# A change to a kernel

A Trainium2 kernel in raw Bass. Each change is traced through the code before it is run; then its result is given, and at the end why.

## The inputs

From the reference program:

~~~python
kernel_name = 'mk_xattn_ffn_d1_seqx_r4_3fc444'
~~~

The reference program's inputs, by name, type and shape:

~~~text
x: float32 [128, 128, 256]
ctx_1024: float32 [128, 128, 256]
L0_xattn_Wq: float32 [256, 256]
L0_xattn_Wk: float32 [256, 256]
L0_xattn_Wv: float32 [256, 256]
L0_xattn_lambda_q1: float32 [8]
L0_xattn_lambda_q2: float32 [8]
L0_xattn_lambda_k1: float32 [8]
L0_xattn_lambda_k2: float32 [8]
L0_ffn_gate_w: float32 [16, 256]
L0_ffn_w_gate: float32 [16, 256, 128]
L0_ffn_w_up: float32 [16, 256, 128]
L0_ffn_w_down: float32 [16, 128, 256]
L0_ffn_ws_gate: float32 [256, 128]
L0_ffn_ws_up: float32 [256, 128]
L0_ffn_ws_down: float32 [128, 256]
~~~

## The kernel

This version passes the check below. Parts that the changes do not touch are left out, as marked.

~~~python
from contextlib import ExitStack
import concourse.bass as bass
from concourse import mybir
ALU = mybir.AluOpType
ACT = mybir.ActivationFunctionType
AX = mybir.AxisListType
F32 = mybir.dt.float32
BF16 = mybir.dt.bfloat16
F32R = mybir.dt.float32r
U32 = mybir.dt.uint32
I32 = mybir.dt.int32
P = 128
HEADS = 16
SUB = 2 * HEADS
PARTS = 3
ROWS = 48
KROWS = ROWS + 2
CHUNK = 4
NCH = 2 * SUB // CHUNK
SLOT = 32
LAMBDA_INIT = 0.8
EPS = 1e-5
ROUTE_SCALE = 2.5
TOPK = 2
COMBINE_AT = (8, 13)
TURN_AT = (7, 12, 15)
class Step:
    def __init__(self, k, off, unroll=2):
        self.k, self.off, self.unroll = k, off, unroll
    def plus(self, n):
        return Step(self.k, self.off + n, self.unroll)
    def idx(self):
        return self.off if self.k is None else self.k * self.unroll + self.off
    def par(self):
        return self.off % 2
    def pair(self):
        return Step(self.k, self.off // 2, self.unroll // 2)
    def is_in(self, lo, hi):
        return self.k is not None or lo <= self.off < hi
def program(nc, x, ctxT, lq1, lk1, lq2, lk2, wqT, wkT, wvT, gate_wT, w_gu, w_dn, ws_gu, ws_dn, out):
    NB, _, D = x.shape
    NS = NB // 2
    T = NB * P
    E = gate_wT.shape[-1]
    NT = T // P + E
    E2 = TOPK * E
    REG = T + 2 * P
    N_FIRST = E // 2 * REG
    N_SECOND = (NT + E) * P
    DK = D // P
    SHH = SUB // 2
    DH = D // HEADS
    HALF = DH // 2
    SW = 2 * P
    HID = w_dn.shape[0]
    VW = 2 * HEADS * SLOT
    RW = 2 * D + 8
    C_POS, C_E, C_W, C_TOK = 2 * D, 2 * D + 2, 2 * D + 4, 2 * D + 6
    NOWHERE = 1 << 22
    RING = 16
# ... lines 61 to 63 left out
    stack_dram = nc.dram_tensor("stack_dram", (2, 2, 2 * PARTS, 2, 2, HALF, SHH, P), BF16, kind="Internal").ap()
    base_dram = nc.dram_tensor("base_dram", (N_FIRST, D), F32, kind="Internal").ap()
    rows_dram = nc.dram_tensor("rows_dram", (N_FIRST, RW - D), F32, kind="Internal").ap()
    rows2_dram = nc.dram_tensor("rows2_dram", (N_SECOND, RW), F32, kind="Internal").ap()
    out_rows = out.rearrange("b p d -> (b p) d")
    with ExitStack() as st:
        def sb(name, shape, dt=F32):
            return st.enter_context(nc.sbuf_tensor(name, shape, dt))
        def ps(name):
            return st.enter_context(nc.psum_tensor(name, [P, 512], F32))
        def sem(name):
            return st.enter_context(nc.semaphore(name))
# ... lines 76 to 88 left out
        def stack(n):
            return stacks.bitcast(BF16)[:, n * SHH * SW:(n + 1) * SHH * SW].rearrange("p (u j t) -> p u j t", u=2, j=SHH)
# ... lines 91 to 117 left out
        att = sb("att", [P, SHH // 2, DH])
        x2 = [sb(f"x2_{i}", [P, 2, D]) for i in range(2)]
        rowt = [sb(f"rowt{i}", [P, 2, RW]) for i in range(2)]
        h2T = sb("h2T", [P, DK, SW])
        sh_t = sb("sh_t", [P, SW])
        sh_g = sb("sh_g", [P, SW])
        sh_h = sb("sh_h", [P, SW])
        lam_in = sb("lam_in", [P, 4, HALF])
        lam_p = sb("lam_p", [P, 2, HALF])
        lam_s = sb("lam_s", [P, 2])
        lam_e = sb("lam_e", [P, 2])
        ident = sb("ident", [P, P])
        in_slot = sb("in_slot", [P, 1])
        lam_col = sb("lam_col", [P, 1])
        identb = sb("identb", [P, P], BF16)
        upper = sb("upper", [P, P], BF16)
        onesb = sb("onesb", [P, P], BF16)
        iota_e = sb("iota_e", [P, E])
        bs1 = sb("bs1", [P, 2, 6])
        mv1 = sb("mv1", [P, 2, 2])
        bs2 = sb("bs2", [P, 2, 6])
        mv2 = sb("mv2", [P, 2, 2])
        ez = sb("ez", [P, 2 * E, 2])
        ez1 = sb("ez1", [P, 2 * E])
        score = sb("score", [P, 2, E])
        top = sb("top", [P, 2, 8])
        topi = sb("topi", [P, 2, 8], U32)
        hot = sb("hot", [P, 2, TOPK, E], BF16)
        no_row = sb("no_row", [P, RW])
        base = sb("base", [P, 2, E2])
        pb = sb("pb", [P, 2, E2])
        hotp = sb("hotp", [P, 2, TOPK, E])
        posi = [sb(f"posi{i}", [P, 2], U32) for i in range(2)]
        first_pos = sb("first_pos", [P, E2])
        sign = sb("sign", [P, E2])
        count = sb("count", [P, E2])
        upto = sb("upto", [E2, E2])
        tiles_i = sb("tiles_i", [P, E2], I32)
        tiles_s = sb("tiles_s", [P, E2], I32)
        tiles_f = sb("tiles_f", [P, E2])
        turn_r = sb("turn_r", [P, E2])
        far_r = sb("far_r", [P, E2])
        stood = sb("stood", [E2, 3])
        tiles_n, turns, far = stood[:, 0:1], stood[:, 1:2], stood[:, 2:3]
        sums = [sb(f"sums{i}", [P, E]) for i in range(4)]
        delta = sb("delta", [P, E])
        near = [sb(f"near{i}", [P, E]) for i in range(2)]
        near_s = [sb(f"near_s{i}", [P, 1]) for i in range(2)]
        last_t = sb("last_t", [E2, 1])
        twice = sb("twice", [E2, 1])
        of_k = sb("of_k", [E2, TOPK])
        jump = sb("jump", [E2, 1])
        iota_t = sb("iota_t", [E2, NT])
        tile_row = sb("tile_row", [1, NT])
        past = sb("past", [E2, NT])
        expert_tab = sb("expert_tab", [1, TOPK * NT], I32)
        row_f = sb("row_f", [1, TOPK * NT])
        row_g = sb("row_g", [1, TOPK * NT])
        over = sb("over", [1, TOPK * NT])
        row_d = sb("row_d", [1, TOPK * NT])
        row_tab = sb("row_tab", [1, TOPK * NT], I32)
        pad_e = sb("pad_e", [1, E])
        pad_f = sb("pad_f", [1, E2])
        pad_tab = sb("pad_tab", [1, E2], I32)
        rows_T = [prob[i // 2][:, i % 2 * DK * P:(i % 2 + 1) * DK * P] for i in range(4)]
        gate = [prob[2][:, i * HID:(i + 1) * HID] for i in range(4)]
        hid = [prob[3][:, i * HID:(i + 1) * HID] for i in range(4)]
        hid_T = [v_sb[0][:, i * P:(i + 1) * P] for i in range(4)]
        d_w, d_x, d_c, d_we = sem("d_w"), sem("d_x"), sem("d_c"), sem("d_we")
        a_wh, v_wl, v_x, a_ch, g_cl = sem("a_wh"), sem("v_wl"), sem("v_x"), sem("a_ch"), sem("g_cl")
        d_res = [sem(f"d_res{i}") for i in range(2)]
        d_qw, d_kw = sem("d_qw"), sem("d_kw")
        d_stk = [[sem(f"d_stk{u}{h}") for h in range(2)] for u in range(2)]
        d_m = [sem(f"d_m{i}") for i in range(2)]
        d_scat = [sem(f"d_scat{i}") for i in range(2)]
        d_pad = sem("d_pad")
        d_row = [sem(f"d_row{i}") for i in range(RING)]
        d_eo = [sem(f"d_eo{i}") for i in range(RING)]
        v_tab, p_tab, v_row, v_pad, v_near = sem("v_tab"), sem("p_tab"), sem("v_row"), sem("v_pad"), sem("v_near")
        p_tp, a_tp = [sem("p_tp2"), sem("p_tp3")], [sem("a_tp2"), sem("a_tp3")]
        p_gu, a_gate = [sem("p_gu2"), sem("p_gu3")], [sem("a_gate2"), sem("a_gate3")]
        v_hid, p_hp = [sem("v_hid2"), sem("v_hid3")], [sem("p_hp2"), sem("p_hp3")]
        a_hT, p_eo = [sem("a_hT2"), sem("a_hT3")], [sem("p_eo2"), sem("p_eo3")]
        v_res = [sem("v_res2"), sem("v_res3")]
        g_ones, g_tok = sem("g_ones"), sem("g_tok")
        p_xT, p_v, p_q, p_k = sem("p_xT"), sem("p_v"), sem("p_q"), sem("p_k")
        p_hT, p_lg, p_pf, p_mT = sem("p_hT"), sem("p_lg"), sem("p_pf"), sem("p_mT")
        p_st, p_pv, p_mx, p_o, a_o = sem("p_st"), sem("p_pv"), sem("p_mx"), sem("p_o"), sem("a_o")
        p_su, p_sd = sem("p_su"), sem("p_sd")
        a_x, a_v, a_q, a_sh, a_dn = sem("a_x"), sem("a_v"), sem("a_q"), sem("a_sh"), sem("a_dn")
        a_k, a_n1, a_n2 = sem("a_k"), sem("a_n1"), sem("a_n2")
        a_h, a_e, a_mT, a_exp, a_lam = sem("a_h"), sem("a_e"), sem("a_mT"), sem("a_exp"), sem("a_lam")
        v_q, v_red, v_mx, v_s1, v_s2 = sem("v_q"), sem("v_red"), sem("v_mx"), sem("v_s1"), sem("v_s2")
        v_mxa, v_ps, v_zero, v_sg, v_sh = sem("v_mxa"), sem("v_ps"), sem("v_zero"), sem("v_sg"), sem("v_sh")
        v_bs, v_rl, v_cb, v_b1, v_b2, v_lam = sem("v_bs"), sem("v_rl"), sem("v_cb"), sem("v_b1"), sem("v_b2"), sem("v_lam")
        v_rt, v_hot, v_pf, v_pos, v_w = sem("v_rt"), sem("v_hot"), sem("v_pf"), sem("v_pos"), sem("v_w")
        g_set, a_qb, g_qs, g_kr, a_kb, g_ks = (sem("g_set"), sem("a_qb"), sem("g_qs"), sem("g_kr"), sem("a_kb"),
                                               sem("g_ks"))
        g_mxa, g_mx = sem("g_mxa"), sem("g_mx")
        g_att, g_x2, g_r1, g_r2, g_nb1, g_nb2 = (sem("g_att"), sem("g_x2"), sem("g_r1"), sem("g_r2"), sem("g_nb1"),
                                                 sem("g_nb2"))
        g_base, g_ve1, g_ve2 = sem("g_base"), sem("g_ve1"), sem("g_ve2")
        passed = sem("passed")
        SETUP = 34
        N_W = 10
        N_SPLIT = 3
        Q_RUNS, K_RUNS = ((0, 0, 3), (3, 0, 2), (5, 0, 1)), ((0, 0, 2), (2, 0, 2), (4, 0, 1), (5, 2, 1))
        PW_Q, PW_K = len(Q_RUNS) * 16, len(K_RUNS) * 16
        STK = 2 * 16
        MR = 2 * 16
        SCAT = 4 * 16
        ROW = (2 * 16, 16)
        BEFORE = (0, 2 * 16 * NT // RING)
        TAB_COUNT, TAB_TILES, TAB_PAST = 3, 7, 22
        RT = 10
        first, lo, hi, end = -4, 4, NS - 6, NS + 2
        def wait(eng, sem, inc, s, j=0, last=None, plain=False):
            if s.k is None:
                v = inc * s.off + j
                if last is not None:
                    v = min(v, inc * last)
                if v > 0:
                    eng.wait_ge(sem, v)
            else:
                eng.wait_ge(sem, s.k * (s.unroll * inc) + (inc * s.off + j))
                if plain or eng.engine in (mybir.EngineType.SP, mybir.EngineType.Pool):
                    eng.sem_inc(passed, 1)
        def wait_par(eng, sems, inc, s, before=0):
            ring = len(sems)
            v = inc * (s.off // ring + 1) + before
            if s.k is None:
                if v > 0:
                    eng.wait_ge(sems[s.off % ring], v)
            else:
                eng.wait_ge(sems[s.off % ring], s.k * (inc * s.unroll // ring) + v)
                if eng.engine in (mybir.EngineType.SP, mybir.EngineType.Pool):
                    eng.sem_inc(passed, 1)
        def pipeline(eng, body, first, lo, hi, end, unroll):
            for it in range(first, lo):
                body(Step(None, it))
            with eng.Fori(0, (hi - lo) // unroll) as k:
                for off in range(unroll):
                    body(Step(k, lo + off, unroll))
            for it in range(hi, end):
                body(Step(None, it))
        def steps(eng, body):
            pipeline(eng, body, first, lo, hi, end, 2)
        NT_HI = 16 + (NT - 23) // 16 * 16
        def tiles(eng, body):
            pipeline(eng, body, -8, 16, NT_HI, NT + 2, 16)
        def load(eng, entry, most):
            return nc.values_load(entry, engines=(eng.engine,), min_val=0, max_val=most,
                                  skip_runtime_bounds_check_because="VectorE clamps the tables' entries")
        def pad_rows(eng, i):
            eng.wait_ge(v_pad, 1)
            for e in range(E if i else 0):
                r = load(eng, pad_tab[0:1, e:e + 1], N_FIRST - P)
                eng.dma_start(rows_dram[bass.ds(r, P), :], no_row[:, D:RW]).then_inc(d_pad, 16)
                eng.dma_start(base_dram[bass.ds(r, P), :], no_row[:, 0:D]).then_inc(d_pad, 16)
            for e in range(E, E if i else E2):
                r = load(eng, pad_tab[0:1, e:e + 1], N_SECOND - P)
                eng.dma_start(rows2_dram[bass.ds(r, P), :], no_row[:, :]).then_inc(d_pad, 16)
        def rnd(ap):
            return ap.bitcast(F32R)
        split_w = [(w_in[:, n, :, :], w_hi[:, n, :, :], w_lo[:, n, :, :]) for n in range(3)]
        block = st.enter_context(nc.Block())
        @block.sync
        def _(sp):
            sp.dma_start(x_in[:, :, :], x_g[0]).then_inc(d_x, 16)
            sp.dma_start(c_in[:, :, :], ctxT[0]).then_inc(d_c, 16)
            for n, src in enumerate((wqT, wkT, wvT)):
                sp.dma_start(w_in[:, n, :, :], src).then_inc(d_w, 16)
            sp.dma_start(gw_sb[:, :, :], gate_wT).then_inc(d_w, 16)
            sp.dma_start(ws_gu_sb[:, :, :], ws_gu).then_inc(d_w, 16)
            sp.dma_start(ws_dn_sb[:, :], ws_dn).then_inc(d_w, 16)
            for n, src in enumerate((lq1, lq2, lk1, lk2)):
                sp.dma_start(lam_in[:, n, :], src.partition_broadcast(P)).then_inc(d_w, 16)
            def put_parts(s, n, part, landed):
                for u in range(2):
                    for h in range(2):
                        wait(sp, d_stk[u][h], STK, s, -STK)
                for r, first, m in (Q_RUNS, K_RUNS)[n]:
                    sp.dma_start(stack_dram[s.par(), n, r:r + m].rearrange("r h u d j t -> (d j) (r h u) t"),
                                 part[:, first:first + m, :].rearrange("p r (v t) -> p (r v) t", t=P)).then_inc(landed, 16)
            def load_stacks(s, u, h):
                p = s.par()
                for n, buf in ((0, q_st[p]), (1, k_st[p])):
                    sp.dma_start(buf[64 * h:64 * h + ROWS, u, :, :].rearrange("p j t -> p (j t)"),
                                 stack_dram[p, n, :, h, u].rearrange("r d j t -> r d (j t)")).then_inc(d_stk[u][h], 16)
            def put_max(s, u):
                wait(sp, a_mT, 2, s, u + 1)
                for h in range(2):
                    row = 64 * h + ROWS
                    sp.dma_start(q_st[s.par()][row:row + 2, u, :, :],
                                 mxT[u][2 * SHH * h:2 * SHH * (h + 1), :]).then_inc(d_m[u], 16)
            def step(it):
                b, n2, xs = it.plus(1), it.plus(2), it.plus(4)
                p = it.par()
                if b.is_in(0, NS):
                    wait(sp, p_st, NCH, it)
                    load_stacks(b, 1, 1)
                if it.is_in(0, NS):
                    put_max(it, 1)
                if b.is_in(0, NS):
                    load_stacks(b, 1, 0)
                if n2.is_in(0, NS):
                    wait(sp, g_qs, 1, n2, 1)
                    put_parts(n2, 0, qp, d_qw)
                    wait(sp, g_ks, 1, n2, 1)
                    put_parts(n2, 1, kp, d_kw)
                if xs.is_in(1, NS):
                    wait(sp, g_cl, 1, xs)
                    sp.dma_start(c_in[:, :, :],
                                 ctxT[bass.ds(xs.idx(), 1)].rearrange("g p k t -> (g p) k t")).then_inc(d_c, 16)
                if n2.is_in(0, NS):
                    wait(sp, p_st, NCH, it, NCH // 2)
                    wait(sp, p_mx, NCH, b, NCH // 2)
                    wait(sp, d_qw, PW_Q, n2, PW_Q)
                    wait(sp, d_kw, PW_K, n2, PW_K)
                    if n2.k is None and n2.off < 2:
                        sp.wait_ge(g_ones, n2.off + 1)
                    load_stacks(n2, 0, 1)
                    load_stacks(n2, 0, 0)
                if b.is_in(0, NS):
                    put_max(b, 0)
                if b.is_in(0, NS):
                    wait(sp, g_x2, 4, it, 0)
                    sp.dma_start(x_res[1 - p][:, :, :],
                                 x_g[bass.ds(b.idx(), 1)].rearrange("g p u d -> (g p) u d")).then_inc(d_res[1 - p], 16)
                if xs.plus(1).is_in(1, NS):
                    wait(sp, a_n1, 2, xs, 2)
                    sp.dma_start(x_in[:, :, :],
                                 x_g[bass.ds(xs.plus(1).idx(), 1)].rearrange("g p u d -> (g p) u d")).then_inc(d_x, 16)
                if it.k is None and 0 <= it.off < lo:
                    e = slice(it.off * E // lo, (it.off + 1) * E // lo)
                    sp.dma_start(w_gu_sb[:, e], w_gu[:, e]).then_inc(d_we, 16)
                    sp.dma_start(w_dn_sb[:, e, :], w_dn[:, e]).then_inc(d_we, 16)
            steps(sp, step)
            pad_rows(sp, 0)
            sp.wait_ge(d_pad, 16 * 3 * E)
            for i in range(2):
                sp.wait_ge(d_scat[i], SCAT * (NS // 2))
            sp.wait_ge(v_row, 2)
            sp.wait_ge(p_st, NCH * NS)
            sp.wait_ge(p_mx, NCH * NS)
            def tile(ph, j):
                t = j.plus(8)
                if t.is_in(0, NT):
                    wait_par(sp, d_eo, 16, t.plus(ph * NT - RING))
                    r = load(sp, row_tab[0:1, bass.ds(t.plus(ph * NT).idx(), 1)], (N_FIRST, N_SECOND)[ph] - P)
                    row, landed = tok[t.off % RING], d_row[t.off % RING]
                    if ph == 0:
                        sp.dma_start(row[:, D:RW], rows_dram[bass.ds(r, P), :]).then_inc(landed, 16)
                        sp.dma_start(row[:, 0:D], base_dram[bass.ds(r, P), :]).then_inc(landed, 16)
                    else:
                        sp.dma_start(row[:, :], rows2_dram[bass.ds(r, P), :]).then_inc(landed, 16)
            for ph in range(TOPK):
                tiles(sp, lambda j: tile(ph, j))
                for i in range(RING):
                    sp.wait_ge(d_eo[i], 16 * (ph + 1) * (NT // RING))
        @block.tensor
        def _(pe):
            pe.wait_ge(d_w, 16 * N_W)
            pe.wait_ge(g_set, SETUP)
            pe.wait_ge(v_wl, N_SPLIT)
            M0, M1 = ms_ps
            OT, TO = o_ps
            def scores(s, k, i):
                u, c = divmod(k, NCH // 2)
                h, p, j = c // 4, s.par(), CHUNK * (c % 4) + i
                return pe.matmul(st_ps[k % 2][:, i * P:(i + 1) * P], k_st[p][64 * h:64 * h + KROWS, u, j, :],
                                 q_st[p][64 * h:64 * h + KROWS, u, j, :], start=True, stop=True)
            def maxima(s, k, i):
                u, c = divmod(k ^ 4, NCH // 2)
                h, p, j = c // 4, s.par(), CHUNK * (c % 4) + i
                return pe.matmul(mx_ps[k % 2][:, i * P:(i + 1) * P], q_st[p][64 * h:64 * h + ROWS, u, j, :],
                                 k_st[p][64 * h:64 * h + ROWS, u, j, :], start=True, stop=True)
            def both(it, b, k, do_c, do_b):
                u = k // (NCH // 2)
                if do_b:
                    if k % 4 == 0:
                        wait(pe, d_stk[u][1 - k // 4 % 2], STK, b, STK)
                    wait(pe, v_red, NCH, b, k - 1)
                if do_c and k % (NCH // 2) == 0:
                    wait(pe, d_m[u], MR, it, MR)
                for i in range(CHUNK):
                    if do_b:
                        mm = maxima(b, k, i)
                        if i == CHUNK - 1:
                            mm.then_inc(p_mx, 1)
                    if do_c:
                        mm = scores(it, k, i)
                        if i == CHUNK - 1:
                            mm.then_inc(p_st, 1)
            def attend(s, k):
                for kk in (k, k + 1):
                    u, c = divmod(kk, NCH // 2)
                    if kk == 0:
                        wait(pe, a_v, 1, s, 1)
                    if kk % 4 == 0:
                        wait(pe, a_o, 4, s, kk // 4)
                    gg = kk // 2 % 2
                    for i in range(2):
                        g = 2 * (kk % 2) + i
                        mm = pe.matmul(OT[SLOT * g:SLOT * (g + 1), gg * SW:(gg + 1) * SW],
                                       v_sb[s.par()][:, (u * HEADS + 2 * c + i) * SLOT:(u * HEADS + 2 * c + i + 1) * SLOT],
                                       prob[kk % 4][:, i * SW:(i + 1) * SW], start=True, stop=True)
                    mm.then_inc(p_pv, 1)
            def turn_out(s, h):
                wait(pe, a_o, 4, s, h + 1)
                for gg in range(2):
                    for i in range(2):
                        out_ps, src = TO[:, (2 * gg + i) * P:(2 * gg + i + 1) * P], oT[h % 2][:, gg, i * P:(i + 1) * P]
                        mm = pe.transpose(out_ps, src, ident[:, :])
                mm.then_inc(p_o, 1)
            def turn_max(s, u):
                wait(pe, (g_mx, v_mx)[u], 1, s, 1, plain=True)
                pe.transpose(TO.bitcast(BF16)[0:2 * SUB, 0:P], mxp[:, u, :, :, :].rearrange("p h r j -> p (h r j)"), identb[:, :]).then_inc(p_mT, 1)
            def turn(src, bank, done):
                for u in range(2):
                    for h in range(DK):
                        mm = pe.transpose(bank[:, h * SW + u * P:h * SW + (u + 1) * P], src[:, u, h * P:(h + 1) * P],
                                          ident[:, :])
                mm.then_inc(done, 1)
            def product(out_ps, still, moving, start, stop):
                pe.matmul(out_ps, rnd(still[0]), rnd(moving[0]), start=start, stop=False)
                pe.matmul(out_ps, rnd(still[0]), rnd(moving[1]), start=False, stop=False)
                return pe.matmul(out_ps, rnd(still[1]), rnd(moving[0]), start=False, stop=stop)
            def project(n, src, bank, m):
                for h in range(DK):
                    mm = product(bank[:, m * SW:(m + 1) * SW], [w[:, n, h, m * P:(m + 1) * P] for w in (w_hi, w_lo)],
                                 [c[:, h, :] for c in src], h == 0, h == DK - 1)
                return mm
            def value(s, u):
                for h in range(DK):
                    mm = product(M0[:, u * SW:(u + 1) * SW], [c[s.par()][:, h, u * P:(u + 1) * P] for c in (c_hi, c_lo)],
                                 [w[:, 2, h, :] for w in (w_hi, w_lo)], h == 0, h == DK - 1)
                return mm
            def gate_up(k):
                for h in range(DK):
                    mm = pe.matmul(M1[:, k * SW:(k + 1) * SW], ws_gu_sb[:, h, k * HID:(k + 1) * HID], h2T[:, h, :],
                                   start=(h == 0), stop=(h == DK - 1))
                return mm
            def logits():
                for u in range(2):
                    for h in range(DK):
                        mm = pe.matmul(M0[:, u * E:(u + 1) * E], h2T[:, h, u * P:(u + 1) * P], gw_sb[:, h, :],
                                       start=(h == 0), stop=(h == DK - 1))
                return mm
            def clear(it, bank, n):
                a, b, d, r = it.plus(3), it.plus(1), it.plus(-1), it.plus(-2)
                users = {"M0": (((a_v, 1, b, 1),), ((a_e, 1, r, 1),), ((a_dn, 1, r, 1),), ((v_pf, 1, r, 1),),
                                ((a_k, 2, a, 2),)),
                         "M1": (((v_x, 1, a, 1),), ((v_sh, 1, r, 1),), ((v_q, 1, a, 1),), ((a_h, 1, d, 1),)),
                         "TO": (((a_mT, 2, it, 2),), ((v_cb, 4, d, 4),), ((v_cb, 4, it, 1),),
                                ((a_mT, 2, b, 1),), ((v_cb, 4, it, 2),), ((v_cb, 4, it, 3),))}[bank]
                for i, user in enumerate(users):
                    if it.k is None or i == (n - 1) % len(users):
                        for sem, inc, s, j in user:
                            wait(pe, sem, inc, s, j if i < n else j - inc, last=NS)
            def side(it, k):
                a, b, d, r = it.plus(3), it.plus(1), it.plus(-1), it.plus(-2)
                do_a, do_b, do_c, do_d, do_r = (s.is_in(0, NS) for s in (a, b, it, d, r))
                if k == 0 and do_a:
                    clear(it, "M1", 0)
                    wait(pe, a_n1, 2, a, 2)
                    turn(xn, M1, p_xT)
                if k in (1, 2) and do_b:
                    if k == 1:
                        clear(it, "M0", 0)
                    mm = value(b, k - 1)
                    if k == 2:
                        mm.then_inc(p_v, 1)
                if k == 2 and do_c:
                    clear(it, "TO", 0)
                    turn_max(it, 1)
                if k in (3, 5) and do_r:
                    if k == 3:
                        clear(it, "M1", 1)
                        wait(pe, a_h, 1, r, 1)
                    mm = gate_up(k // 2 - 1)
                    if k == 5:
                        mm.then_inc(p_su, 1)
                if k == 3 and do_r:
                    clear(it, "M0", 1)
                    logits().then_inc(p_lg, 1)
                if k == 4 and do_d:
                    clear(it, "TO", 1)
                    turn_out(d, 3)
                if k in TURN_AT and do_c:
                    h = TURN_AT.index(k)
                    clear(it, "TO", (2, 4, 5)[h])
                    turn_out(it, h)
                if k in (8, 9) and do_r:
                    if k == 8:
                        clear(it, "M0", 2)
                        wait(pe, v_sh, 1, r, 1)
                    u = k - 8
                    mm = pe.matmul(M0[:, u * D:(u + 1) * D], sh_h[:, u * P:(u + 1) * P], ws_dn_sb[:, :], start=True, stop=True)
                    if k == 9:
                        mm.then_inc(p_sd, 1)
                if k in (9, 10) and do_a:
                    if k == 9:
                        clear(it, "M1", 2)
                        wait(pe, v_x, 1, a, 1)
                    mm = project(0, (x_hi, x_lo), M1, k - 9)
                    if k == 10:
                        mm.then_inc(p_q, 1)
                if k == 10 and do_b:
# ... lines 527 to 549 left out
            def step(it):
                b, d = it.plus(1), it.plus(-1)
                for k in range(NCH):
                    cur, prev = it.is_in(0, NS), k < 2 and d.is_in(0, NS)
                    if cur or prev or k >= 2:
                        if it.is_in(0, NS + (1 if k < 2 else 0)):
                            wait(pe, a_exp, NCH, it, k - 1)
                    both(it, b, k, cur, b.is_in(0, NS))
                    if k == 1 and prev:
                        attend(d, NCH - 2)
                    elif k % 2 and k > 1 and cur:
                        attend(it, k - 3)
# ... lines 562 to 579 left out
            pe.matmul(M1[0:1, NT:2 * NT], jump[:, :], past[:, :], start=True, stop=True).then_inc(p_tab, 1)
            pe.wait_ge(a_exp, NCH * NS)
            pe.wait_ge(v_red, NCH * NS)
            pe.wait_ge(v_cb, 4 * NS)
            pe.wait_ge(a_o, 4 * NS)
# ... lines 585 to 587 left out
            def expert_of(ph, t):
                if (ph, t.k is None, t.off) not in held:
                    held[ph, t.k is None, t.off] = load(pe, expert_tab[0:1, bass.ds(t.plus(ph * NT).idx(), 1)], E - 1)
                return held[ph, t.k is None, t.off]
# ... lines 592 to 631 left out
        def _(act):
            M0, M1 = ms_ps
            TO = o_ps[1]
# ... lines 635 to 640 left out
            def copy_max(s, u):
                wait(act, p_mT, 2, s, u + 1)
                wait(act, d_m[u], MR, s)
                nc.scalar.activation(mxT[u][:, :], TO.bitcast(BF16)[0:2 * SUB, 0:P], ACT.Copy).then_inc(a_mT, 1)
            def norm(s, src, mv, nb, dst, g_nb, a_done):
                wait(act, g_nb, 2, s, 2)
                for u in range(2):
                    nc.scalar.activation(dst[:, u, :], src[:, u, :], ACT.Identity, bias=nb[:, u:u + 1],
                                         scale=mv[:, u, 1:2]).then_inc(a_done, 1)
            def copy_out(s, h):
                wait(act, p_pv, NCH, s, 4 * (h + 1))
                wait(act, p_o, 4, s, h - 1)
                halves = [(oT[h % 2][:, :, i * P:(i + 1) * P], o_ps[0][:, :].rearrange("p (g i n) -> p g i n", g=2, i=2)[:, :, i])
                          for i in range(2)]
                nc.scalar.activation(*halves[0], ACT.Copy)
                nc.scalar.activation(*halves[1], ACT.Identity, scale=lam_col[:, 0:1]).then_inc(a_o, 1)
            def step(it):
                a, b, k2, d, xs, r = it.plus(3), it.plus(1), it.plus(2), it.plus(-1), it.plus(4), it.plus(-2)
                do_a, do_b, do_k, do_c, do_d, do_xs, do_r = (s.is_in(0, NS) for s in (a, b, k2, it, d, xs, r))
                for k in range(NCH):
                    if do_c:
                        wait(act, p_st, NCH, it, k + 1)
                        wait(act, p_pv, NCH, it, k - 3)
                        nc.scalar.activation(prob[k % 4][:, :], st_ps[k % 2][:, :], ACT.Exp,
                                             scale=float(HALF) ** -0.5).then_inc(a_exp, 1)
# ... lines 666 to 673 left out
                    if k == 3 and do_b:
                        wait(act, p_v, 1, b, 1)
                        wait(act, p_pv, NCH, it)
                        nc.scalar.activation(v_sb[b.par()][:, :].rearrange("p (u h d) -> p u h d", u=2,
                                                                              h=HEADS)[:, :, :, 0:DH],
# ... lines 679 to 755 left out
        def _(dve):
            v = nc.vector
            M0, M1 = ms_ps
            TO = o_ps[1]
# ... lines 760 to 782 left out
            def low(s, bank, a_done, high, out, v_done):
                wait(dve, a_done, 1, s, 1)
                v.tensor_tensor(rnd(out[:, :, :]), bank[:, :], high[:, :, :], ALU.subtract).then_inc(v_done, 1)
            def rest(s, bank, a_done, part, tmp, g_done, v_done):
                wait(dve, a_done, 1, s, 1)
                wait(dve, g_done, 1, s)
                v.tensor_tensor(tmp[:, :], bank[:, :], part[:, 0, :], ALU.subtract).then_inc(v_done, 1)
            def reduce_max(s, k):
                u, c = divmod(k ^ 4, NCH // 2)
                wait(dve, p_mx, NCH, s, k + 1)
                if k % (NCH // 2) == 0:
                    wait(dve, (g_mx, v_mx)[u], 1, s)
                v.tensor_reduce(mx[:, u, c * CHUNK:(c + 1) * CHUNK],
                                mx_ps[k % 2][:, :].rearrange("p (c n) -> p c n", c=CHUNK), AX.X,
                                ALU.max).then_inc(v_red, 1)
                if k == NCH - 1:
                    wait(dve, v_red, NCH, s, k + 1)
                    wait(dve, p_mT, 2, s)
                    v.tensor_reduce(mxp[:, u, :, 0, :], mx[:, u, :].rearrange("p (h j one) -> p h j one", h=2, one=1), AX.X,
# ... lines 802 to 805 left out
            def combine(s, h):
                o = o_ps[1][:, :].rearrange("p (s d) -> p s d", s=SHH)
                wait(dve, p_o, 4, s, h + 1)
                wait(dve, v_cb, 4, s, h)
                v.reciprocal(rl[:, :], o[:, :, DH]).then_inc(v_rl, 1)
                wait(dve, v_rl, 4, s, h + 1)
                wait(dve, g_att, 4, s, h - 1)
                v.tensor_tensor(o_sc[h % 2][:, :, :], o[:, :, 0:DH],
                                rl[:, :].unsqueeze(2).to_broadcast([P, SHH, DH]), ALU.mult).then_inc(v_cb, 1)
            def stats(s, src, st_b, mv, v_b, v_s, g_done):
                wait(dve, g_done, 2, s)
                for u in range(2):
                    v.bn_stats(st_b[:, u, :], src[:, u, :]).then_inc(v_b, 1)
                for u in range(2):
                    wait(dve, v_b, 2, s, u + 1, plain=True)
                    v.bn_aggr(mv[:, u, :], st_b[:, u, :]).then_inc(v_s, 1)
            def shared_hidden(s):
                wait(dve, a_sh, 1, s, 1)
                v.scalar_tensor_tensor(sh_g[:, :], sh_t[:, :], 1.0, M1[:, 0:SW], ALU.add, ALU.mult).then_inc(v_sg, 1)
                wait(dve, v_sg, 1, s, 1)
                wait(dve, p_sd, 1, s)
                v.scalar_tensor_tensor(sh_h[:, :], sh_g[:, :], 0.5, M1[:, SW:2 * SW], ALU.mult, ALU.mult).then_inc(v_sh, 1)
            def best_two(s):
                wait(dve, a_e, 1, s, 1)
                v.tensor_reduce(ez1[:, :], ez[:, :, :], AX.X, ALU.add).then_inc(v_rt, 1)
                wait(dve, v_rt, RT, s, 1)
                v.reciprocal(score[:, :, :], ez1[:, :].rearrange("p (u e) -> p u e", u=2)).then_inc(v_rt, 1)
                wait(dve, v_rt, RT, s, 2, plain=True)
                for u in range(2):
                    v.max(top[:, u, :], score[:, u, :]).then_inc(v_rt, 1)
                wait(dve, v_rt, RT, s, 4, plain=True)
                for u in range(2):
                    v.max_index(topi[:, u, :], top[:, u, :], score[:, u, :]).then_inc(v_rt, 1)
            def choice(s):
                row = rowt[s.par()]
                wait(dve, v_rt, RT, s, 6)
                v.tensor_copy(row[:, :, C_E:C_E + TOPK], topi[:, :, 0:TOPK]).then_inc(v_rt, 1)
                wait(dve, v_rt, RT, s, 7)
                v.tensor_tensor(hot[:, :, :, :], iota_e[:, :].unsqueeze(1).unsqueeze(1).to_broadcast([P, 2, TOPK, E]),
                                row[:, :, C_E:C_E + TOPK].unsqueeze(3).to_broadcast([P, 2, TOPK, E]),
                                ALU.is_equal).then_inc(v_hot, 1)
# ... lines 847 to 869 left out
            def positions(s):
                row = rowt[s.par()]
                wait(dve, v_ps, 3, s, 3)
                v.tensor_reduce(row[:, :, C_POS:C_POS + TOPK], hotp[:, :, :, :], AX.X, ALU.add,
                                apply_absolute_value=True).then_inc(v_w, 1)
                wait_par(dve, d_scat, SCAT, s.plus(-2))
                with nc.allow_low_precision(reason="one place among zeros, a whole number below 2**24"):
                    v.tensor_reduce(posi[s.par()][:, :], hotp[:, :, 0, :], AX.X, ALU.add,
                                    apply_absolute_value=True).then_inc(v_pos, 1)
            def step(it):
                a, b, d, xs, r = it.plus(3), it.plus(1), it.plus(-1), it.plus(4), it.plus(-2)
                do_a, do_b, do_c, do_d, do_xs, do_r = (s.is_in(0, NS) for s in (a, b, it, d, xs, r))
                for k in range(NCH):
                    if do_b:
                        reduce_max(b, k)
# ... lines 885 to 912 left out
            def tab(ins):
                ins.then_inc(v_tab, 1)
                n_tab[0] += 1
                dve.wait_ge(v_tab, n_tab[0])
# ... lines 917 to 991 left out
        def _(gp):
# ... lines 993 to 1040 left out
            def norm_terms(s, mv, nb, ve_n, v_s, g_ve, g_r, g_nb):
                wait(gp, v_s, 2, s, 2)
                g.tensor_scalar(ve_n[:, :], mv[:, :, 1], EPS, None, ALU.add).then_inc(g_ve, 1)
                wait(gp, g_ve, 1, s, 1)
                g.tensor_tensor(mv[:, :, 1], ve_n[:, :], neghalf[:, :], ALU.pow).then_inc(g_r, 1)
                wait(gp, g_r, 1, s, 1)
                for u in range(2):
                    g.tensor_scalar(nb[:, u:u + 1], mv[:, u, 0:1], mv[:, u, 1:2], -1.0, ALU.mult,
                                    ALU.mult).then_inc(g_nb, 1)
            def first_maxima(s):
                wait(gp, v_red, NCH, s, NCH // 2)
                wait(gp, p_mT, 2, s, -1)
                g.tensor_copy(mxp[:, 0, :, 0, :], mx[:, 0, :].rearrange("p (h j) -> p h j", h=2)).then_inc(g_mxa, 1)
                wait(gp, g_mxa, 1, s, 1)
                g.tensor_tensor(mxp[:, 0, :, 1, :], mx[:, 0, :].rearrange("p (h j) -> p h j", h=2), mxp[:, 0, :, 0, :], ALU.subtract).then_inc(g_mx, 1)
            def shared_add(s):
                wait(gp, a_dn, 1, s, 1)
                wait(gp, a_n2, 2, s, 2)
                wait(gp, g_x2, 4, s, 4)
                g.tensor_tensor(rowt[s.par()][:, :, 0:D], sh_o[:, :, :], x2[s.par()][:, :, :], ALU.add).then_inc(g_base, 1)
            def context_low(s):
                wait(gp, a_ch, 1, s, 1)
                g.tensor_tensor(rnd(c_lo[s.par()][:, :, :]), c_in[:, :, :], c_hi[s.par()][:, :, :], ALU.subtract).then_inc(g_cl, 1)
            def key_rest(s):
                wait(gp, a_k, 2, s, 2)
                wait(gp, g_ks, 1, s)
                g.tensor_tensor(k_rest[:, :], k_all[:, :], kp[:, 0, :], ALU.subtract).then_inc(g_kr, 1)
            def split(s, tmp, part, a_second, g_done):
                wait(gp, a_second, 1, s, 1)
                g.tensor_tensor(part[:, 2, :], tmp[:, :], part[:, 1, :], ALU.subtract).then_inc(g_done, 1)
# ... lines 1071 to 1086 left out
            def numbers(s):
                if s.k is not None or s.off >= 2:
                    ids = rowt[s.par()].bitcast(U32)[:, :, C_TOK]
                    g.tensor_scalar(ids, ids, 2 * SW, None, ALU.add).then_inc(g_tok, 1)
            def scatter(s, u, part):
                p = s.par()
                at = bass.IndirectOffsetOnAxis(ap=posi[p][:, u:u + 1], axis=0)
                if part == 0:
                    g.indirect_dma_start(base_dram[:, :], at, rowt[p][:, u, 0:D], None).then_inc(d_scat[p], 16)
                else:
                    g.indirect_dma_start(rows_dram[:, :], at, rowt[p][:, u, D:RW], None).then_inc(d_scat[p], 16)
# ... lines 1098 to 1154 left out
def kernel(x, ctx_1024, L0_xattn_Wq, L0_xattn_Wk, L0_xattn_Wv, L0_xattn_lambda_q1, L0_xattn_lambda_q2,
# ... lines 1156 to 1160 left out
    def contract_rows(w):
        w = np.asarray(w)
        return w.reshape(w.shape[0] // P, P, w.shape[1]).transpose(1, 0, 2)
    def dims_first(w):
        w = np.asarray(w).T
        return w.reshape(w.shape[0], 2, SUB // 2, -1).transpose(0, 1, 3, 2).reshape(w.shape)
    def features_first(c):
        b, t, f = np.asarray(c).shape
        return np.asarray(c).reshape(b // 2, 2, t, f // P, P).transpose(0, 4, 3, 1, 2).reshape(b // 2, P, f // P, 2 * t)
# ... lines 1170 to 1183 left out
    for name, a in laid.items():
        a = np.ascontiguousarray(a)
        arrays["in_" + name] = a
        args[name] = nc.dram_tensor("in_" + name, a.shape, mybir.dt.from_np(a.dtype), kind="ExternalInput").ap()
    out = nc.dram_tensor("out", x.shape, F32, kind="ExternalOutput").ap()
# ... lines 1189 to 1192 left out
~~~

## The check

Each version is built for the chip and then run in the instruction-level simulator with its race detector on. The run must end, and the outputs must be finite and agree with the reference within bounds. A version can fail by a data race, a semaphore race, a deadlock, NaN or inf, wrong values, a read of memory that it has not written, or a refusal by the build. The simulator fills memory that was never written with NaN and refuses most reads of bytes that still belong to an earlier tile.

## Change 1, to the kernel above

~~~diff
--- before.py
+++ after.py
@@ -316,13 +316,13 @@
                 if b.is_in(0, NS):
                     wait(sp, p_st, NCH, it)
                     load_stacks(b, 1, 1)
-                if it.is_in(0, NS):
-                    put_max(it, 1)
-                if b.is_in(0, NS):
                     load_stacks(b, 1, 0)
                 if n2.is_in(0, NS):
                     wait(sp, g_qs, 1, n2, 1)
                     put_parts(n2, 0, qp, d_qw)
+                if it.is_in(0, NS):
+                    put_max(it, 1)
+                if n2.is_in(0, NS):
                     wait(sp, g_ks, 1, n2, 1)
                     put_parts(n2, 1, kp, d_kw)
                 if xs.is_in(1, NS):
~~~

### Trace

1. The diff, in order.
- Hunk part 1: `put_max(it, 1)` leaves its place between `load_stacks(b, 1, 1)` and `load_stacks(b, 1, 0)`. The two loads (q_st, k_st, u=1, d_stk[1][*]) now run back to back under one `b` guard.
- Part 2: `put_max(it, 1)` (mxT[1] to q_st rows 48:50 and 112:114, wait a_mT, increments d_m[1]) now follows `put_parts(n2, 0, qp, d_qw)`.
- Part 3: the `n2` guard is split. The g_ks wait and the key `put_parts` follow put_max.

2. Does `load_stacks(b, 1, 0)` lose a guard by no longer following the a_mT wait? It overwrites q_st and k_st[1-p], u=1, rows 0:48. The last readers are scores(it-1) and maxima(it-1). `wait(sp, p_st, NCH, it)` is 16·it, the last score of it-1. Maxima(it-1) were issued a step earlier on PE, and the Trainium skill's TensorE page says matmuls complete in program order. That wait precedes both loads, so it closes the reuse. At it=-1 the value is negative and nothing has read the buffers.

3. Is stack_dram for b written before the earlier load? In SP step it-1, `wait(sp, d_qw, PW_Q, n2, PW_Q)` and the d_kw wait covered sample it+1=b. At it=-1, step -2 waited for 48 and 64, which is all of sample 0. Closed.

4. Does the query `put_parts` now overwrite a stack still being read? It writes stack_dram[it%2], read by load_stacks(it). It waits `d_stk[u][h]` ≥ 32·(it+2)-32 = 32·(it+1). Could b's increments on d_stk[1][*] fill that count? b's loads follow p_st ≥ 16·it. Before PE issued scores(it-1, 12..15), `both` waited d_stk[1][1] and then d_stk[1][0] for sample it at k=8 and k=12. The it loads had therefore landed before b's were issued. Trip it=4: p_st ≥ 64, d_stk ≥ 160 already met. The old order also had both loads ahead of this wait, so no wait has changed meaning.

5. Can the delayed put_max touch live bytes? It writes rows 48:50 and 112:114, while load_stacks writes 0:48 and 64:112, so they are disjoint. Its former readers are scores(it-2), finished under p_st ≥ 16·it. mxT[1] is kept by `wait(act, d_m[u], MR, s)` in copy_max: 32·s requires the previous copy to have landed. The source is guarded by a_mT ≥ 2·it+2, which travels with the function. PE still waits d_m[1] ≥ 32·(it+1) before scores at k=8.

6. Does the new edge g_qs(n2) → put_max(it,1) → d_m[1] → scores(it, 8) make a cycle? The wait is g_qs ≥ it+3. `project(0, ...)` serves a=it+3 at k=9,10, so sample it+2 is projected in PE step it-1, before any score of it. For it=4, p_q ≥ 7 comes in step 3. M1's user list places v_q for a after that projection and before the later a_h user. PE's transposes for d wait on v_q, apparently within the same step; their exact k is left out.

7. The remainder is a_qb on ACT, then `split` on Pool. If ACT issued a_qb for it+2 after exp(it, 8), it would wait p_st ≥ 16·it+9, which needs d_m[1], closing a cycle. A Pool place behind late work of sample it would do likewise. The ACT and Pool placement lines are left out, so this stays open. The printed bound, `wait(dve, g_done, 1, s)` in `rest` for a, requires g_qs(it+2) only before v_q(it+3) in step it. It neither proves nor excludes a late place. The projection happens about fourteen PE groups before k=8 of step it, leaving much room for an early split.

8. Does the qp copy depend on SP work behind it? Rewriting qp for n2 needs d_qw of it+1, issued in SP step it-1. The c_in and x_in loads still follow both put_parts, as before. The d_stk waits concern sample it, already landed. No printed SP edge feeds back.

9. The ends. At it=-4 and -3 the query put, the key put and put_max are all off. At it=-2 and -1 the parts go out while put_max is off. At it=0 g_qs ≥ 3 precedes put_max. In the loop all guards hold. At it=NS-2 and NS-1 n2 is off and put_max runs without the g_qs wait. d_m[1] totals 32·NS, as PE and ACT expect.

10. No data or semaphore fault appears. The only real danger is a deadlock through the unprinted place of a_qb or its split. The riskiest new access is the earlier `load_stacks(b, 1, 0)`, closed by `wait(sp, p_st, NCH, it)`. The forecast is a pass, with deadlock as the residual risk.

Verdict before the run: it passes the check (chance of passing: 77 in 100).

### Result

The version failed with a semaphore race.

~~~text
SemaphoreRace: SP (I-121) increments semaphore 115:d_stk10 from 32 to 48 and is not ordered after PE (I-2355)'s wait for it >= 32, which can be met by SP (I-92) (incremented it to 16), SP (I-93) (incremented it to 32) and also by SP (I-93) (incremented it to 32) and this update: on hardware the wait may pass after either.
~~~

## Trying a fix

The message says that SP's I-121 raises d_stk[1][0] from 32 to 48 without order after PE's wait for 32. The count of 32 belongs to sample 0: `both` makes that wait in PE step -1 at k=12. I-92 and I-93 are sample 0's two loads; I-121 is sample 1's first, from `load_stacks(b, 1, 0)` in SP step 0. There `wait(sp, p_st, NCH, it)` asks for 0 and emits nothing. Before the change, `put_max(it, 1)` stood ahead and waited for a_mT >= 2, after PE's `turn_max(it, 1)` in step 0. Moving it removed that order. One repair is an edge from past PE's k=12 wait. Sixteen p_mx counts for sample it give it, and placed ahead of both loads they also cover d_stk[1][1].

~~~diff
--- before.py
+++ after.py
@@ -316,4 +316,5 @@
                 if b.is_in(0, NS):
                     wait(sp, p_st, NCH, it)
+                    wait(sp, p_mx, NCH, it, NCH)
                     load_stacks(b, 1, 1)
                     load_stacks(b, 1, 0)
~~~

At it=0 the new wait asks for p_mx >= 16, whose last increment follows PE's k=12 wait. SP's later `put_parts` wait on the same semaphore is ordered too. At it=-1 it asks for 0; from it=1 on, p_st already implies it. PE needs none of the held loads to finish sample it's maxima, so the wait adds no cycle. The remaining risk is the unprinted query split: if it comes late, g_qs ahead of `put_max` could deadlock. Chance of passing: 80 in 100.

The patched version passed the check.

The pass confirms the cause; the patched version was not run on a chip. The patch cures the fault and keeps the new order of `put_max`. At it=0 it holds `load_stacks(b, 1, 1)` as well, though the message named only `d_stk[1][0]`, and asks for 16 where 13 counts already follow PE's k=12 wait. The deadlock feared from the unprinted query split did not occur.

## Why change 1 failed

For a wait for at least a count, an increment that it did not count is safe when ordered after that wait, or after the increments that the wait counted. The message applies this rule. At it=0 the load of sample 1 had neither order once `put_max(it, 1)` no longer stood before it; from it=1 the p_st wait supplies it.

The Trainium skill's DMA page supports the rule: DMAs in flight on one semaphore add partial completions, so a later one can fill an earlier one's count.

The trace in hindsight. Step 4 asked the right question and closed it wrongly. It stated that PE's waits for `d_stk[1][1]` and `d_stk[1][0]` come before scores(it-1, 12..15), so "The it loads had therefore landed before b's were issued". At it=0 there are no scores of sample -1, and p_st ≥ 0 orders nothing. The loop trip it=4 was worked; the first live one was not.

The same step said "no wait has changed meaning" because both loads already preceded the `put_parts` wait. It overlooked that `load_stacks(b, 1, 0)` had stood behind put_max's a_mT wait. Step 2 examined that lost wait only for buffer reuse, tried it=-1 and skipped it=0. Step 10 repeated the error: it called the earlier load closed by `wait(sp, p_st, NCH, it)` and a deadlock the only real danger. The `if v > 0` test in `wait`, with `do_b` true and `do_c` false in PE step -1, showed the gap.

The deadlock left open in step 7 did not occur in the patched version, which keeps this put_max order and passes.

To carry over. When a DMA moves ahead of a wait in a software pipeline, evaluate each remaining guard at the first sample whose semaphore is reused, where a count of 0 emits no wait. Check that the new increment is ordered after the consumer's semaphore wait or after the increments which that wait counts, as well as after the buffer's readers.
